# A change to a kernel

A Trainium2 kernel in Tile for eight cores. Each change is traced through the code before it is run; then its result is given, and at the end why.

## The reference

~~~python
import numpy as np
import jax
import jax.numpy as jnp
def _softmax(x, axis=-1):
    return jax.nn.softmax(x, axis=axis)
def _gelu(x):
    return jax.nn.gelu(x, approximate=True)
def _silu(x):
    return jax.nn.silu(x)
def _sigmoid(x):
    return jax.nn.sigmoid(x)
def _layernorm(x, axis=-1, eps=1e-5):
    m = jnp.mean(x, axis=axis, keepdims=True)
    v = jnp.var(x, axis=axis, keepdims=True)
    return (x - m) / jnp.sqrt(v + eps)
def _scatter_add(tgt, idx, src, axis=0):
    return tgt.at[idx].add(src)
def _segment_sum(src, seg, n):
    return jax.ops.segment_sum(src, seg, n)
kernel_name = 'mk_adj_preln_d1_adj_512_4799a3'
def setup_float32(seed: int = 0):
    np.random.seed(seed)
    _w = jnp.asarray
    def _rec_inputs():
        import jax
        import jax.numpy as jnp
        _gk = jax.random.key(0)
        x = -0.0002928 + 1 * jax.random.normal(jax.random.fold_in(_gk, 1), (8192, 512), jnp.float32)
        _a = jax.random.bernoulli(jax.random.fold_in(_gk, 2), 0.000488281, (8192, 8192))
        _a = jnp.logical_or(_a, jnp.swapaxes(_a, -1, -2))
        _a = jnp.logical_or(_a, jnp.eye(8192, dtype=bool))
        _af = _a.astype(jnp.float32)
        _af = _af * jax.random.uniform(jax.random.fold_in(_gk, 3), (8192, 8192), jnp.float32, 0.05, 5.41998)
        adj = _af
        return x, adj
    x, adj = _rec_inputs()
    def _L0_gnn_setup():
        import jax, jax.numpy as jnp
        import numpy as np
        N = 8192
        D = 512
        EPS = 1e-12
        key = jax.random.key(0)
        k1, k2 = jax.random.split(key)
        cur = jax.random.normal(k1, (N, D), dtype=jnp.float32)
        incidence_m = jax.random.normal(k2, (N, N), dtype=jnp.float32)
        return {'cur': cur, 'incidence_m': incidence_m}
    _L0_gnn_all = _L0_gnn_setup()
    _L0_gnn_in = {k: v for k, v in _L0_gnn_all.items() if k in ()}
    del _L0_gnn_all
    return {
        "x": x,
        "adj": adj,
    }
def reference_float32(x, adj):
    import jax
    import jax.numpy as jnp
    def _L0_gnn_ref(cur, incidence_m):
        import jax, jax.numpy as jnp
        import numpy as np
        N = 8192
        D = 512
        EPS = 1e-12
        mask = incidence_m > 0
        head = jax.lax.stop_gradient(mask.astype(incidence_m.dtype))
        head = head / jnp.maximum(jnp.sqrt(jnp.sum(head * head, axis=-1, keepdims=True)), EPS)
        inc = incidence_m + head
        edge_fea = inc @ cur
        edge_degree = jnp.sum(inc, axis=-1, keepdims=True)
        return edge_fea / edge_degree
    h = jnp.maximum(_layernorm(x, axis=-1), 0.0)
    x = x + _L0_gnn_ref(h, adj)
    return x
_drawn_inputs = setup_float32
def setup_float32(seed=0):
    import zlib
    import numpy as np
    out = dict(_drawn_inputs(seed))
    spreads = {}
    factors = {}
    for name, (base, spread) in spreads.items():
        noise = np.random.default_rng([zlib.crc32(name.encode()), seed]).standard_normal(out[name].shape)
        drawn = base * np.exp(spread * noise) if base else spread * noise
        out[name] = jnp.asarray(drawn.astype(out[name].dtype))
    for name, factor in factors.items():
        out[name] = (out[name] * factor).astype(out[name].dtype)
    return out
def setup_inputs():
    return {k: jnp.asarray(v).astype(jnp.bfloat16) for k, v in setup_float32(0).items()}
def reference(**inputs):
    out = reference_float32(**{k: v.astype(jnp.float32) for k, v in inputs.items()})
    return jax.tree.map(lambda v: v.astype(jnp.bfloat16), out)
~~~

## The kernel

This version passes the check below.

~~~python
import concourse.bass as bass
from concourse import mybir
AF = mybir.ActivationFunctionType
ALU = mybir.AluOpType
BF = mybir.dt.bfloat16
F16 = mybir.dt.float16
F32 = mybir.dt.float32
U32 = mybir.dt.uint32
ET = mybir.EngineType
GROUPS = [list(range(8))]
NB = 8
def input_shard_spec():
    return {
        "x": (("core_a", "core_b", "hbm"), None),
        "adj": (("core_a", "core_b", "hbm"), None),
    }
def kernel(tc, ins, outs):
    nc = tc.nc
    x, adj, out = ins["x"], ins["adj"], outs[0]
    adj_v = adj[:, :].rearrange("(i m c e) (r q f) -> m e q c i r f", i=4, m=4, c=32, e=2, r=8, q=4)
    out_v = out[:, :].rearrange("(r i m c e) d -> m e i c r d", r=8, i=4, m=4, c=32, e=2)
    x_v = x[:, :].rearrange("(i m c e) d -> m i c e d", i=4, m=4, c=32, e=2)
    with (
        tc.sbuf_pool(name="one", bufs=1) as one,
        tc.sbuf_pool(name="work", bufs=2) as wk,
        tc.psum_pool(name="ps", bufs=4) as pp,
    ):
        nc.scalar.preload_act_table_set("sqrt_and_others")
        xs = one.tile([128, 8, 512], BF, name="xs")
        A, S, SQ, RP, DEG, AT, PS = {}, {}, {}, {}, {}, {}, {}
        tiny = one.tile([128, 1], F32, name="tiny")
        nc.vector.memset(tiny[:], -1.1754944e-38)
        epsc = one.tile([128, 1], F32, name="epsc")
        nc.vector.memset(epsc[:], 1e-5)
        half = one.tile([128, 1], F32, name="half")
        nc.vector.memset(half[:], 4096.0)
        Bq = one.tile([128, 128], BF, name="Bq")
        nc.gpsimd.memset(Bq[:], 1.0)
        for q in range(4):
            v = Bq[32 * q:32 * q + 32, :].rearrange("p (b i) -> p b i", b=4)
            nc.gpsimd.affine_select(out=v, in_=v, compare_op=ALU.is_equal, fill=0.0, base=0,
                                    pattern=[[0, 4], [-1, 32]], channel_multiplier=1)
        sel = one.tile([128, 2, 4], F32, name="sel")
        nc.vector.memset(sel[:], 0.0)
        for q in range(4):
            nc.vector.memset(sel[32 * q:32 * q + 32, :, q:q + 1], 1.0)
        Ht = [one.tile([128, 8, 512], BF, name=f"H{t}") for t in range(8)]
        def load(b, eng):
            if b not in A:
                A[b] = wk.tile([128, 4, 8, 256], BF, name="a", bufs=3)
            for i in range(4):
                for q in range(4):
                    eng.dma_start(out=A[b][32 * q:32 * q + 32, i], in_=adj_v[b // 2, b % 2, q, :, i])
        def flat(b, i):
            return A[b][:, i].rearrange("p r f -> p (r f)")
        def junk():
            return wk.tile([128, 2048], BF, name="junk", bufs=1)
        def sign(b, i, cnt):
            nc.scalar.activation(junk()[:], flat(b, i), AF.Sign, bias=tiny[:], accum_out=cnt[:, i:i + 1])
        def dve_count(b, i, cnt):
            j = wk.tile([128, 2048], BF, name="hd", bufs=3)
            nc.vector.tensor_scalar(out=j[:], in0=flat(b, i), scalar1=0.0, scalar2=0.0, op0=ALU.is_gt, op1=ALU.add,
                                    accum_out=cnt[:, i:i + 1])
            nc.vector.tensor_scalar(out=cnt[:, i:i + 1], in0=cnt[:, i:i + 1], scalar1=2.0, scalar2=-2048.0,
                                    op0=ALU.mult, op1=ALU.add)
        def count_mm(b, ch, i0=0, i1=4):
            pc = pp.tile([128, 4], F32, name="pc", bufs=2)
            nc.tensor.matmul(pc[:, i0:i1], Bq[:], ch[:, i0:i1], start=True, stop=True)
            if i0 == 0:
                SQ[b] = wk.tile([128, 4], F32, name="sq", bufs=3)
            nc.scalar.activation(SQ[b][:, i0:i1], pc[:, i0:i1], AF.Sqrt, bias=half[:], scale=0.5)
        def recip_s(b, i0=0, i1=4):
            if i0 == 0:
                S[b] = wk.tile([128, 4], F32, name="s", bufs=3)
            nc.vector.tensor_scalar(out=S[b][:, i0:i1], in0=SQ[b][:, i0:i1], scalar1=1e-12, scalar2=None, op0=ALU.max)
            nc.vector.reciprocal(S[b][:, i0:i1], S[b][:, i0:i1])
        def asum(b, i):
            if i == 0:
                RP[b] = wk.tile([128, 4], F32, name="rp", bufs=3)
            nc.scalar.activation(junk()[:], flat(b, i), AF.Copy, accum_out=RP[b][:, i:i + 1])
        HD = {}
        def p_head(b, m, i0=0, i1=4):
            if (b, m) not in HD:
                HD[b, m] = wk.tile([128, 4, 8, 64], BF, name="hd", bufs=3)
            for i in range(i0, i1):
                nc.vector.tensor_scalar(out=HD[b, m][:, i], in0=A[b][:, i, :, 64 * m:64 * m + 64], scalar1=0.0,
                                        scalar2=S[b][:, i:i + 1], op0=ALU.is_gt, op1=ALU.mult)
        def p_add(b, m, i0=0, i1=4):
            hd = HD[b, m][:, i0:i1]
            nc.vector.tensor_tensor(out=hd, in0=A[b][:, i0:i1, :, 64 * m:64 * m + 64], in1=hd, op=ALU.add)
        def p_tr(b, m, i0=0, i1=4):
            if (b, m) not in AT:
                AT[b, m] = wk.tile([128, 8, 128], U32, name="AT", bufs=9)
            nc.vector.transpose(out=AT[b, m][:].rearrange("p r (i c) -> p i r c", i=4)[:, i0:i1],
                                in_=HD[b, m][:, i0:i1].bitcast(U32))
        def mm(b, m, e, r, d0=0, d1=512):
            if b == 0:
                ps = PS.setdefault((0, 0), None) or pp.tile([128, 512], F32, name="ps", bufs=4)
                PS[0, 0] = ps
                ps = ps[:, d0:d1]
            else:
                if (b, d0) not in PS:
                    PS[b, d0] = pp.tile([128, 512], F32, name="ps", bufs=4)
                ps = PS[b, d0][:, :d1 - d0]
            w = AT[b, m][:, r, :].bitcast(BF).rearrange("p (i e) -> p i e", e=2)
            nc.tensor.matmul(ps, w[:, :, e], Ht[2 * m + e][:, r, d0:d1],
                             start=(m + e + r == 0 and (b > 0 or d0 == 0)), stop=(m == 3 and e == 1 and r == 7))
        def deg_prep(b):
            hl2 = wk.tile([128, 2, 4], BF, name="hl2")
            nc.vector.tensor_copy(out=hl2[:, 0, :], in_=RP[b][:])
            nc.vector.tensor_tensor(out=hl2[:, 1, :], in0=RP[b][:], in1=hl2[:, 0, :], op=ALU.subtract)
            return hl2
        def deg_mm(b, hl2):
            pd = pp.tile([128, 8], F32, name="pd", bufs=2)
            nc.tensor.matmul(pd[:], Bq[:], hl2[:].rearrange("p a b -> p (a b)"), start=True, stop=True)
            return pd[:].rearrange("p (a b) -> p a b", a=2)
        def deg_fin(b, pd):
            dj = wk.tile([128, 2, 4], F32, name="dj")
            d1 = wk.tile([128, 1], F32, name="d1")
            deg = wk.tile([128, 1], F32, name="deg")
            nc.vector.tensor_tensor_reduce(out=dj[:, 0, :], in0=SQ[b][:], in1=sel[:, 0, :],
                                           scale=1.0, scalar=0.0, op0=ALU.mult, op1=ALU.add, accum_out=d1[:])
            nc.vector.tensor_tensor_reduce(out=dj[:], in0=pd, in1=sel[:],
                                           scale=1.0, scalar=d1[:], op0=ALU.mult, op1=ALU.add, accum_out=deg[:])
            nc.vector.reciprocal(deg[:], deg[:])
            DEG[b] = deg
        def fin(b, d0=0, d1=512):
            n = d1 - d0
            o = wk.tile([128, n], BF, name=f"o{n}")
            nc.vector.scalar_tensor_tensor(out=o[:], in0=PS[b, d0][:, :n], scalar=DEG[b][:], in1=xs[:, b, d0:d1],
                                           op0=ALU.mult, op1=ALU.add)
            recv = wk.tile([128, 8, n], BF, name="recv")
            with tc.collective(replica_groups=GROUPS, sems=1, shared_outs=[recv[:]]) as cc:
                inc = cc.remote_dma_broadcast_einops(recv[:], o[:], remote_sem=cc.sems[0],
                                                     repeat="R p f -> S p R f")
                cc.wait_inc(cc.sems[0], inc, acquire=[recv[:]])
            eng = nc.sync if b >= 6 else nc.gpsimd
            for i in range(4):
                eng.dma_start(out=out_v[b // 2, b % 2, i][:, :, d0:d1], in_=recv[32 * i:32 * i + 32])
        with tc.manual_schedule(engines={ET.PE, ET.DVE, ET.Activation, ET.SP}):
            for m in range(0, 4, 2):
                for i in range(4):
                    nc.sync.dma_start(
                        out=xs[32 * i:32 * i + 32, 2 * m:2 * m + 4, :].rearrange("c (m e) d -> c m (e d)", m=2),
                        in_=x_v[m:m + 2, i].rearrange("m c e d -> c m (e d)"))
            load(0, nc.sync)
            load(1, nc.sync)
            st = one.tile([128, 8, 6], F32, name="st")
            mv = one.tile([128, 8, 2], F32, name="mv")
            rstd = one.tile([128, 8], F32, name="rstd")
            nmr = one.tile([128, 8], F32, name="nmr")
            A[2] = wk.tile([128, 4, 8, 256], BF, name="a", bufs=3)
            a2 = A[2][:].rearrange("p i r f -> p (i r f)")
            hx = wk.tile([128, 6, 512], BF, name="recv")
            hl = ([hx[:, 0, :]] + [a2[:, 4096 * t + 1792:4096 * t + 2304] for t in range(2)]
                  + [hx[:, t, :] for t in range(1, 6)])
            ev = []
            def at(t, f, *args):
                ev.append((t, len(ev), f, args))
            def run():
                for _, _, f, args in sorted(ev, key=lambda v: v[:2]):
                    f(*args)
                ev.clear()
            CNT, HL2 = {}, {}
            def warm(n):
                PS[1, 0] = pp.tile([128, 512], F32, name="ps", bufs=4)
                for _ in range(n):
                    nc.tensor.matmul(PS[1, 0][:], Bq[:], xs[:, 0, :], start=True, stop=True)
            def do_sign(b, i, on_dve=False):
                if i == 0:
                    CNT[b] = wk.tile([128, 4], F16, name="cnt", bufs=3)
                with nc.allow_low_precision(reason="a count up to 2048 is exact in fp16"):
                    (dve_count if on_dve else sign)(b, i, CNT[b])
            def do_cmm(b, i0=0, i1=4):
                count_mm(b, CNT.pop(b), i0, i1)
            def do_deg_prep(b):
                HL2[b] = deg_prep(b)
            def do_deg(b):
                deg_fin(b, deg_mm(b, HL2.pop(b)))
            def piece(t, b, m):
                at(t, p_head, b, m)
                at(t + 2.2, p_add, b, m)
                at(t + 4.6, p_tr, b, m)
            def piece_now(t, b, m):
                at(t, p_head, b, m)
                at(t + 0.001, p_add, b, m)
                at(t + 0.002, p_tr, b, m)
            for t in range(8):
                nc.vector.bn_stats(out=st[:, t, :], in_=xs[:, t, :])
            for t in range(8):
                nc.vector.bn_aggr(out=mv[:, t, :], in_=st[:, t, :])
            do_sign(0, 0)
            nc.scalar.activation(rstd[:], mv[:, :, 1], AF.Sqrt, bias=epsc[:])
            do_sign(0, 1, True)
            nc.vector.reciprocal(rstd[:], rstd[:])
            nc.vector.scalar_tensor_tensor(out=nmr[:], in0=mv[:, :, 0], scalar=-1.0, in1=rstd[:],
                                           op0=ALU.mult, op1=ALU.mult)
            for t in range(2):
                nc.vector.tensor_scalar(out=hl[t], in0=xs[:, t, :], scalar1=mv[:, t, 0:1],
                                        scalar2=rstd[:, t:t + 1], op0=ALU.subtract, op1=ALU.mult)
            with tc.collective(replica_groups=GROUPS, sems=10, shared_outs=[h[:] for h in Ht]) as cc:
                used = []
                def bcast(t, d0, d1):
                    sem = cc.sems[len(used)]
                    used.append(sem)
                    dst = Ht[t][:, :, d0:d1]
                    inc = cc.remote_dma_broadcast_einops(dst, hl[t][:, d0:d1], remote_sem=sem,
                                                         repeat="R p f -> S p R f")
                    cc.wait_inc(sem, inc, acquire=[dst])
                def send(t):
                    if t < 2:
                        nc.vector.tensor_scalar(out=hl[t], in0=hl[t], scalar1=0.0, scalar2=None, op0=ALU.max)
                        bcast(t, 0, 256)
                        bcast(t, 256, 512)
                    else:
                        nc.scalar.activation(hl[t], xs[:, t, :], AF.Relu, bias=nmr[:, t:t + 1],
                                             scale=rstd[:, t:t + 1])
                        bcast(t, 0, 512)
                at(19, do_sign, 0, 2)
                at(20.5, do_sign, 0, 3, True)
                at(21.4, do_cmm, 0)
                at(21.7, warm, 18)
                at(22.2, recip_s, 0)
                for i in range(3):
                    at((21.9, 24, 26)[i], do_sign, 1, i)
                at(22.3, p_head, 0, 0)
                at(23.4, p_add, 0, 0)
                at(24.5, send, 0)
                at(24.6, send, 1)
                at(25, p_tr, 0, 0)
                at(26.6, do_sign, 1, 3, True)
                at(27.8, p_head, 0, 1)
                at(27.9, do_cmm, 1)
                at(28.7, recip_s, 1)
                at(29.1, p_head, 1, 0)
                at(29.4, p_add, 1, 0)
                at(29.5, p_tr, 1, 0)
                at(29.6, p_add, 0, 1)
                at(29.7, p_tr, 0, 1)
                for t in range(2, 8):
                    at(29.2, send, t)
                run()
            at(32, load, 2, nc.sync)
            for k, (m, b) in enumerate(((1, 1), (2, 0), (2, 1), (3, 0), (3, 1))):
                piece_now(35 + 3.6 * k, b, m)
            def mms(t, b, m, e):
                for r in range(8):
                    at(t + 0.263 * r, mm, b, m, e, r)
            for m in range(4):
                for b in range(2):
                    for e in range(2):
                        if m + b == 0:
                            for d0 in (0, 256):
                                for r in range(8):
                                    at(29 + 2.1 * e + d0 / 256 + 0.1 * r, mm, b, m, e, r, d0, d0 + 256)
                        else:
                            mms(29.8 + 8.4 * m + 4.2 * b + 2.1 * e, b, m, e)
            for i in range(4):
                at(34 + 2 * i, asum, 0, i)
                at(42 + 2 * i, asum, 1, i)
                at((46.5, 48.4, 50.3, 51.5)[i], do_sign, 2, i, i == 3)
                at(58.5 + 2 * i, do_sign, 3, i)
            at(50, load, 3, nc.sync)
            at(54.7, do_cmm, 2)
            at(55.4, recip_s, 2)
            for b in range(2):
                at(48 + b, do_deg_prep, b)
                at(56.5 + 0.3 * b, do_deg, b)
            LAST = ((0, 384), (384, 512))
            def T(b):
                return 64.2 + 16.8 * (b - 2)
            for b in range(2, NB):
                for m in range(4):
                    piece({2: 55.5 + 3.6 * m, 3: T(b) - 9.5 + 4 * m}.get(b, T(b) - 12 + 4.2 * m), b, m)
                    for e in range(2):
                        if b < NB - 1:
                            mms(T(b) + 4.2 * m + 2.1 * e, b, m, e)
                        else:
                            for d0, d1 in LAST:
                                for r in range(8):
                                    at(T(b) + 16.8 * d0 / 512 + (d1 - d0) / 512 * (4.2 * m + 2.1 * e + 0.26 * r),
                                       mm, b, m, e, r, d0, d1)
                for i in range(4):
                    at((T(b) + (4 if b == 2 else 0.8) if b < NB - 1 else T(b) - 8) + 2 * i, asum, b, i)
                    if b >= 4:
                        at(T(b) - 26 + 2 * i, do_sign, b, i)
                if b >= 3:
                    z = 0.4 if b == 3 else 0
                    at(T(b) - 13.6 + z, do_cmm, b)
                    at(T(b) - 12.4 + z, recip_s, b)
                if b >= 4:
                    at(T(b) - 45, load, b, nc.sync)
                at(T(b) + (15.8 if b < NB - 1 else 2), do_deg_prep, b)
                at(T(b) + (19.5 if b < NB - 1 else 5.5), do_deg, b)
            for b in range(NB - 1):
                at(T(b + 1) + 3 if b > 1 else 64.3 + 4 * b, fin, b)
            for d0, d1 in LAST:
                at(T(NB - 1) + 16.8 * d1 / 512 + 0.2, fin, NB - 1, d0, d1)
            run()
~~~

## The check

Each version is built for the chip and then run in the instruction-level simulator with its race detector on. The run must end, and the outputs must be finite and agree with the reference within bounds. A version can fail by a data race, a semaphore race, a deadlock, NaN or inf, wrong values, a read of memory that it has not written, or a refusal by the build. The simulator fills memory that was never written with NaN and refuses most reads of bytes that still belong to an earlier tile. Tile gives a tile its slot at its first write; tiles of one tag take their slots in the order in which the code first writes them, while other ready work may be reordered; a deadlock over slots is found when the kernel is built.

## Change 1, to the kernel above

~~~diff
--- before.py
+++ after.py
@@ -1,3 +1,4 @@
+import itertools
 import concourse.bass as bass
 from concourse import mybir
 AF = mybir.ActivationFunctionType
@@ -154,13 +155,14 @@
             hx = wk.tile([128, 6, 512], BF, name="recv")
             hl = ([hx[:, 0, :]] + [a2[:, 4096 * t + 1792:4096 * t + 2304] for t in range(2)]
                   + [hx[:, t, :] for t in range(1, 6)])
-            ev = []
+            ev, seq = [], itertools.count()
             def at(t, f, *args):
-                ev.append((t, len(ev), f, args))
-            def run():
-                for _, _, f, args in sorted(ev, key=lambda v: v[:2]):
+                ev.append((t, next(seq), f, args))
+            def run(until=1e9):
+                todo = sorted((v for v in ev if v[0] < until), key=lambda v: v[:2])
+                ev[:] = [v for v in ev if v[0] >= until]
+                for _, _, f, args in todo:
                     f(*args)
-                ev.clear()
             CNT, HL2 = {}, {}
             def warm(n):
                 PS[1, 0] = pp.tile([128, 512], F32, name="ps", bufs=4)
@@ -198,6 +200,20 @@
             for t in range(2):
                 nc.vector.tensor_scalar(out=hl[t], in0=xs[:, t, :], scalar1=mv[:, t, 0:1],
                                         scalar2=rstd[:, t:t + 1], op0=ALU.subtract, op1=ALU.mult)
+            for k, (m, b) in enumerate(((1, 1), (2, 0), (2, 1), (3, 0), (3, 1))):
+                piece_now(35 + 3.6 * k, b, m)
+            def mms(t, b, m, e):
+                for r in range(8):
+                    at(t + 0.263 * r, mm, b, m, e, r)
+            for m in range(4):
+                for b in range(2):
+                    for e in range(2):
+                        if m + b == 0:
+                            for d0 in (0, 256):
+                                for r in range(8):
+                                    at(29 + 2.1 * e + d0 / 256 + 0.1 * r, mm, b, m, e, r, d0, d0 + 256)
+                        else:
+                            mms(29.8 + 8.4 * m + 4.2 * b + 2.1 * e, b, m, e)
             with tc.collective(replica_groups=GROUPS, sems=10, shared_outs=[h[:] for h in Ht]) as cc:
                 used = []
                 def bcast(t, d0, d1):
@@ -237,32 +253,21 @@
                 at(29.5, p_tr, 1, 0)
                 at(29.6, p_add, 0, 1)
                 at(29.7, p_tr, 0, 1)
-                for t in range(2, 8):
+                for t in range(2, 6):
                     at(29.2, send, t)
-                run()
-            at(32, load, 2, nc.sync)
-            for k, (m, b) in enumerate(((1, 1), (2, 0), (2, 1), (3, 0), (3, 1))):
-                piece_now(35 + 3.6 * k, b, m)
-            def mms(t, b, m, e):
-                for r in range(8):
-                    at(t + 0.263 * r, mm, b, m, e, r)
-            for m in range(4):
-                for b in range(2):
-                    for e in range(2):
-                        if m + b == 0:
-                            for d0 in (0, 256):
-                                for r in range(8):
-                                    at(29 + 2.1 * e + d0 / 256 + 0.1 * r, mm, b, m, e, r, d0, d0 + 256)
-                        else:
-                            mms(29.8 + 8.4 * m + 4.2 * b + 2.1 * e, b, m, e)
+                for i in range(4):
+                    at(34 + 2 * i, asum, 0, i)
+                at(43, send, 6)
+                at(43.1, send, 7)
+                at(36.5, load, 2, nc.sync)
+                run(43.15)
             for i in range(4):
-                at(34 + 2 * i, asum, 0, i)
-                at(42 + 2 * i, asum, 1, i)
-                at((46.5, 48.4, 50.3, 51.5)[i], do_sign, 2, i, i == 3)
+                at(43.2 + 2 * i, asum, 1, i)
+                at((51.2, 53.1, 55, 52.7)[i], do_sign, 2, i, i == 3)
                 at(58.5 + 2 * i, do_sign, 3, i)
             at(50, load, 3, nc.sync)
-            at(54.7, do_cmm, 2)
-            at(55.4, recip_s, 2)
+            at(57.2, do_cmm, 2)
+            at(57.9, recip_s, 2)
             for b in range(2):
                 at(48 + b, do_deg_prep, b)
                 at(56.5 + 0.3 * b, do_deg, b)
@@ -271,7 +276,7 @@
                 return 64.2 + 16.8 * (b - 2)
             for b in range(2, NB):
                 for m in range(4):
-                    piece({2: 55.5 + 3.6 * m, 3: T(b) - 9.5 + 4 * m}.get(b, T(b) - 12 + 4.2 * m), b, m)
+                    piece({2: 58 + 3.6 * m, 3: T(b) - 9.5 + 4 * m}.get(b, T(b) - 12 + 4.2 * m), b, m)
                     for e in range(2):
                         if b < NB - 1:
                             mms(T(b) + 4.2 * m + 2.1 * e, b, m, e)
~~~

### Trace

1. Hunks in order.
 - `import itertools`: a name only.
 - `ev, seq`, `at`, `run(until=1e9)`: events carry a running number. `run` issues only events with `v[0] < until` and keeps the rest.
 - The `piece_now` loop, `mms` and the b = 0, 1 matmul loops move ahead of the collective. They touch tags `hd` and `AT`, PSUM tag `ps`, and `Ht`.
 - Inside the collective: `send` 2..5 stay at 29.2, `send` 6 and 7 move to 43 and 43.1, `asum(0, i)` joins, `load(2)` goes from 32 to 36.5, then `run(43.15)`.
 - After it: `asum(1, i)` from 42 + 2i to 43.2 + 2i (tags `rp`, `junk`). `do_sign(2, i)` goes to 51.2, 53.1, 55, 52.7. `do_cmm(2)` goes to 57.2 and `recip_s(2)` to 57.9.
 - Pieces of b = 2 start at 58 instead of 55.5.

2. The queue helper. `todo` is sorted on the first two fields, and `seq` makes the second unique, so callables are never compared. `ev[:] = ...` mutates the list that `at` closes over, so kept events survive into the last `run()`. An event at exactly 43.1 is issued by `run(43.15)`. Moving `mms` upward is sound by name: `mm`, `piece_now` and `at` are defined above it. The helper closes clean.

3. PE order in the first run. `warm` at 21.7 creates `PS[1, 0]`, and `mm(0, 0, ...)` at 29 creates `PS[0, 0]`. For b = 0, d0 = 0, e = 0, r = 0, `start` is true. The d0 = 256 half at 30 has `start` false, finds its bits clear after the bank-wide clear that the Trainium skill's PSUM page describes, and overwrites. `mm(1, 0, 0, 0)` at 34 has `b > 0`, so it starts over the warm data. Does every matmul find its `AT`? `AT[0, 0]` comes at 25 and is used at 29; `AT[1, 0]` at 29.5 for 34; `AT[0, 1]` at 29.7 for 38.2; `AT[1, 1]` at 35.002 for 42.4; `AT[1, 3]` at 49.402 for 59.2. All precede their use.

4. Matmuls now read `Ht` inside the collective. Before 43.15 they read `Ht[0]`..`Ht[3]` only: m = 1, b = 1, e = 0 reaches r = 2 at 42.926, and r = 3 falls at 43.189. Each of those tiles had its `cc.wait_inc(sem, inc, acquire=[dst])` traced by 29.2, ahead of the reads at 38.2 (`Ht[2]`) and 40.3 (`Ht[3]`). `Ht[4]` is read from 46.6 and `Ht[6]` from 55, after sends 4 and 6. Semaphore use is 4 for t = 0, 1 and 6 for t = 2..7, which is 10 and matches `sems=10`.

5. Can delaying sends 6 and 7 close a cycle across cores? Their ScalarE `Relu` stands behind `asum(0, 0..3)`, which needs only `A[0]` and `junk`. Neither waits on a matmul or on a peer, so no cycle is visible in the printed lines.

6. `load(2)` at 36.5 overwrites `A[2]`, part of which is `hl[1]` (1792..2304) and `hl[2]` (5888..6400). Sends 1 and 2 are traced at 24.6 and 29.2, before it. Sends 6 and 7 read `hx[:, 4]` and `hx[:, 5]`, not `A[2]`. The load is a write after a tracked read. How a broadcast's source read is released inside an open collective is not printed, so this remains a residual doubt, not a finding.

7. b = 2 chain. `CNT[2]` is created by i = 0 at 51.2, before the DVE count i = 3 at 52.7. All four columns exist by 55, and `do_cmm(2)` reads at 57.2. `S[2]` at 57.9 precedes `p_head(2, 0)` at 58. Transposes come at 62.6, 66.2, 69.8 and 73.4, against matmuls at 64.2, 68.4, 72.6 and 76.8. Tag `hd` holds at most two piece tiles at once (at 71.5, (2,3) and (3,0)), under `bufs=3`. Sound.

8. Slots of tag `a`. `A[3]` at 50 takes the slot of `A[0]`, last read at 45.801. `A[4]` at 52.8 takes that of `A[1]`, last read at 49.401. `A[5]` at 69.6 takes that of `A[2]`, which `p_add(2, 3)` at 71.0 and `asum(2, 3)` at 74.2 still read. SP stalls there, but those readers need nothing from SP after `load(5)`: `do_sign(4)` at 71.8 needs `load(4)`, which is earlier on SP. No cycle.

9. The row sums of b = 1. Does `do_deg_prep(1)` still follow all four `asum(1, i)`? The unchanged line is `at(48 + b, do_deg_prep, b)`, which puts b = 1 at 49. The changed line `at(43.2 + 2 * i, asum, 1, i)` gives 43.2, 45.2, 47.2 and 49.2. The removed line gave 42, 44, 46 and 48. So i = 3 has moved past 49, and the sort issues `do_deg_prep(1)` before `asum(1, 3)`.

10. Following it. `asum(1, 0)` creates `RP[1]` as [128, 4], and columns 0..2 are written by `accum_out=RP[b][:, i:i + 1]`. At 49, `nc.vector.tensor_copy(out=hl2[:, 0, :], in_=RP[b][:])` reads all four columns. Does anything else write column 3? `RP` has no memset, and `asum` is its only writer. Tile's dependencies follow the traced order, so the later write at 49.2 waits for the read rather than the reverse. `RP[1]` is the second tile of a three-slot tag, so its slot held no earlier `rp` tile. Column 3 is therefore never written when VectorE reads it, on every schedule.

11. Consequence. The NaN enters `hl2[:, 0, 3]` and `hl2[:, 1, 3]`. `deg_mm(1)` at 56.8 multiplies by `Bq`, whose zeros do not remove a NaN. `deg_fin` multiplies by `sel` and sums, so `DEG[1]` would be NaN on every partition, and `fin(1)` at 68.3 would send it out.

12. The same test for b = 0: `asum(0, 3)` at 40 precedes 48, sound. For b = 2: `asum` ends at 74.2 and `do_deg_prep(2)` is at 80, sound. Only b = 1 is broken.

13. Weighing. Step 10 is certain and comes from two printed numbers, 49 and 49.2. Step 6 is at most possible. The forecast is a read of the unwritten fourth column of `RP[1]`, with NaN in the output as its consequence if the read itself is not what is reported.

Verdict before the run: it reads memory that it has not written, or goes out of bounds (chance of passing: 3 in 100).

### Result

The version read memory that it had not written, or went out of bounds.

~~~text
concourse.bass_interp.WorkerFailure: Worker process crashed during simulation: 1 (exit code 1), 2 (exit code 1), 3 (exit code 1), 4 (exit code 1), 5 (exit code 1), 6 (exit code 1), 7 (exit code 1), 8 (exit code 1)
Worker 1 raised RuntimeError: Attempt to read data for sbuf tensor rp_429 (id: 59) accessed memory that's partially uninitialized
(The other workers' errors are in this exception's `raised`, and on stderr.)
~~~

## Trying a fix

Step 9 found this: rp_429 in worker 1's line is a tile of tag `rp`, by step 10 likely `RP[1]`, whose unwritten fourth column makes it partially uninitialized. `do_deg_prep(1)` has to follow 49.2; moving it to 49.5 keeps the changed `asum` times.

~~~diff
--- before.py
+++ after.py
@@ -270,5 +270,5 @@
             at(57.9, recip_s, 2)
             for b in range(2):
-                at(48 + b, do_deg_prep, b)
+                at(48 + 1.5 * b, do_deg_prep, b)
                 at(56.5 + 0.3 * b, do_deg, b)
             LAST = ((0, 384), (384, 512))
~~~

`do_deg_prep(1)` at 49.5 now follows all four row sums and still precedes `do_deg(1)` at 56.8. VectorE then waits for `asum(1, 3)`, which needs only `A[1]` and `junk`, so no cycle arises, and the `hl2` slots are unaffected. The first failure may have hidden a race of `load(2)` with the sends from `A[2]` inside the open collective. That doubt is small beside the certain repair. Chance of passing: 87 in 100.

The patched version passed the check.

The run confirms the order: with the copy at 49.5 the check passes, though the patched version was not run on a chip. The patch cures the fault and keeps every changed time of `asum`. It gives up only the earlier place of `do_deg_prep(1)`; b = 0 stays at 48. The hidden race it feared was not reported.

## Why change 1 failed

`run` sorts by time, then by the order of the `at` calls, and takes no account of data. Under Tile's traced order a read traced before a write does not wait for it. In the passing kernel `at(42 + 2 * i, asum, 1, i)` ended at 48, which protected the copy.

On a chip. The output would be wrong too (inferred from the code, not run). The copy would take leftover bytes, and the real fourth sum would never reach `hl2`. `sel` picks column 3 for partitions 96 to 127, so at least those 32 rows would get a wrong degree. A NaN left there would spread through `Bq` and `sel` to all 128.

The trace in hindsight. Steps 9 and 10 decided it, and both hold. One side remark gives a wrong reason.

Step 2: "`seq` makes the second unique, so callables are never compared". The key `v[:2]` holds no callable, so uniqueness is not the reason.

Step 11's NaN output was not reached, since the read stopped the run.

Step 6 rested on unprinted release rules. The patched version keeps those lines and passes, which settles the doubt for the simulator, not for the chip. Step 5's doubt about a cycle closes likewise.

To carry over. When a change shifts the times of a loop of partial writes in a hand-ordered schedule, compare the time of each write with that of every reader of the bytes it writes, including readers whose lines the change leaves alone.
